# A change to a kernel

A Trainium2 kernel in raw Bass. Each change is traced through the code before it is run; then its result is given, and at the end why.

## The inputs

From the reference program:

~~~python
kernel_name = 'mk_adj_preln_d1_adj_r2_3d62bc'
_drawn_inputs = setup_inputs
def setup_inputs(seed: int=0):
    np.random.seed(seed)
    _w = jnp.asarray
    def _rec_inputs():
        import jax
        import jax.numpy as jnp
        _gk = jax.random.key(seed)
        x = 7.22e-05 + 1 * jax.random.normal(jax.random.fold_in(_gk, 1), (64, 128, 128), jnp.float32)
        _a = jax.random.bernoulli(jax.random.fold_in(_gk, 2), 0.03125, (64, 128, 128))
        _a = jnp.logical_or(_a, jnp.swapaxes(_a, -1, -2))
        _a = jnp.logical_or(_a, jnp.eye(128, dtype=bool))
        _af = _a.astype(jnp.float32)
        adj = _af
        _nm = jnp.ones((64, 128), dtype=bool)
        nodemask = jnp.where(_nm, 1.0, 0.0).astype(jnp.float32)
        return (x, adj, nodemask)
    x, adj, nodemask = _rec_inputs()
    def _L0_gnn_setup():
        import jax, jax.numpy as jnp
        import numpy as np
        B, N, D, C, L = (64, 256, 128, 128, 5)
        EDGE_P = 0.02
        def _gru_cell(m, h, w_ih, w_hh, b_ih, b_hh):
            gi = m @ w_ih.T + b_ih
            gh = h @ w_hh.T + b_hh
            i_r, i_z, i_n = jnp.split(gi, 3, axis=-1)
            h_r, h_z, h_n = jnp.split(gh, 3, axis=-1)
            r = jax.nn.sigmoid(i_r + h_r)
            z = jax.nn.sigmoid(i_z + h_z)
            n = jnp.tanh(i_n + r * h_n)
            return (1.0 - z) * n + z * h
        key = jax.random.key(seed)
        ks = jax.random.split(key, 8)
        x = jax.random.normal(ks[0], (B, N, D), dtype=jnp.float32)
        adj = (jax.random.uniform(ks[1], (B, N, N)) < EDGE_P).astype(jnp.float32)
        mask = jnp.ones((B, N), dtype=jnp.float32)
        s = 1.0 / np.sqrt(C).astype(np.float32)
        weight = jax.random.uniform(ks[2], (L, C, C), minval=-s, maxval=s, dtype=jnp.float32)
        w_ih = jax.random.uniform(ks[3], (3 * C, C), minval=-s, maxval=s, dtype=jnp.float32)
        w_hh = jax.random.uniform(ks[4], (3 * C, C), minval=-s, maxval=s, dtype=jnp.float32)
        b_ih = jax.random.uniform(ks[5], (3 * C,), minval=-s, maxval=s, dtype=jnp.float32)
        b_hh = jax.random.uniform(ks[6], (3 * C,), minval=-s, maxval=s, dtype=jnp.float32)
        return dict(x=x, adj=adj, mask=mask, weight=weight, w_ih=w_ih, w_hh=w_hh, b_ih=b_ih, b_hh=b_hh)
    _L0_gnn_all = _L0_gnn_setup()
    _L0_gnn_in = {k: v for k, v in _L0_gnn_all.items() if k in ('weight', 'w_ih', 'w_hh', 'b_ih', 'b_hh')}
    del _L0_gnn_all
    return {'x': x, 'adj': adj, 'nodemask': nodemask, 'L0_gnn_weight': _L0_gnn_in['weight'], 'L0_gnn_w_ih': _L0_gnn_in['w_ih'], 'L0_gnn_w_hh': _L0_gnn_in['w_hh'], 'L0_gnn_b_ih': _L0_gnn_in['b_ih'], 'L0_gnn_b_hh': _L0_gnn_in['b_hh']}
def setup_inputs(seed=0):
    import zlib
    import numpy as np
    out = dict(_drawn_inputs(seed))
    spreads = {}
    factors = {}
    for name, (base, spread) in spreads.items():
        noise = np.random.default_rng([zlib.crc32(name.encode()), seed]).standard_normal(out[name].shape)
        drawn = base * np.exp(spread * noise) if base else spread * noise
        out[name] = jnp.asarray(drawn.astype(out[name].dtype))
    for name, factor in factors.items():
        out[name] = (out[name] * factor).astype(out[name].dtype)
    return out
~~~

## The kernel

This version passes the check below. Lines that stand in the diff are not repeated here, as marked.

~~~python
from contextlib import ExitStack
import concourse.bass as bass
from concourse import mybir
ALU = mybir.AluOpType
ACT = mybir.ActivationFunctionType
F32 = mybir.dt.float32
F32R = mybir.dt.float32r
F16 = mybir.dt.float16
P = 128
GRAPHS = 4
COLS = GRAPHS * P
SLOTS = 4
GATES = 3
EPS = 1e-5
NAT_SCALE = 2.0 ** 11
DMA = 16
FIRST, MIDDLE, LAST = range(3)
def gnn_kernel(nc, x, adj, mask, weight_t, w_ih_t, w_hh_t, b_ih, b_hh, out):
    B, L = x.shape[0], weight_t.shape[1]
    GROUPS = B // GRAPHS
    WAVES = GROUPS // SLOTS
    ITEMS = L * SLOTS
    V = 2 * GATES * P
    KEPT = (L - 1) * SLOTS
    assert L - 1 == SLOTS
    assert x.shape[1] == P and x.shape[2] == P and GROUPS % SLOTS == 0 and L >= 3 and WAVES >= 2
    x_g = x.rearrange("(g b) n d -> g n b d", b=GRAPHS)
    adj_g = adj.rearrange("(g b) i j -> g i b j", b=GRAPHS)
    out_g = out.rearrange("(g b) n d -> g n b d", b=GRAPHS)
    with ExitStack() as ctx:
        def sb(name, shape, dt=F32):
            return ctx.enter_context(nc.sbuf_tensor(name, shape, dt))
        def bank(name):
            return ctx.enter_context(nc.psum_tensor(name, [P, COLS], F32))
        def sem(name):
            return ctx.enter_context(nc.semaphore(name))
        wt = sb("wt", [P, L, P])
        wih = sb("wih", [P, GATES * P])
        whh = sb("whh", [P, GATES * P])
        whh_hl = sb("whh_hl", [P, V], F32R)
        v_all = sb("v_all", [P, L * V], F32R)
        v_cur = sb("v_cur", [P, V], F32R)
        bih = sb("bih", [P, GATES])
        bhh = sb("bhh", [P, GATES])
        bsum = sb("bsum", [P, GATES])
        ident = sb("ident", [P, P])
        minus_half = sb("minus_half", [P, GRAPHS])
        table_in, table_out = sb("table_in", [P, 1]), sb("table_out", [P, 1])
        x_in = sb("x_in", [P, SLOTS * GRAPHS, P])
        x_res = [sb(f"x_res{s}", [P, GRAPHS, P]) for s in range(SLOTS)]
        mask_s = [sb(f"mask{s}", [P, GRAPHS]) for s in range(SLOTS)]
        adj_in = [sb(f"adj_in{s}", [P, COLS]) for s in range(SLOTS)]
        edges = [sb(f"edges{s}", [P, COLS], F16) for s in range(SLOTS)]
        hT = [sb(f"hT{s}", [P, COLS]) for s in range(SLOTS)]
# ... lines 55 to 73 stand in the diff
        ps_v = [ps_in, ps_hn, ps_z, ps_r[1], ps_out]
        w_loaded, wih_loaded, whh_loaded, b_loaded = sem("w_loaded"), sem("wih_loaded"), sem("whh_loaded"), sem("b_loaded")
        x_loaded = [sem(f"x_loaded{s}") for s in range(SLOTS)]
        adj_loaded = [sem(f"adj_loaded{s}") for s in range(SLOTS)]
        res_loaded = [sem(f"res_loaded{s}") for s in range(SLOTS)]
        stored = [sem(f"stored{s}") for s in range(SLOTS)]
        zeroed, ident_ready, bias_ready = sem("zeroed"), sem("ident_ready"), sem("bias_ready")
        whh_hi_ready, whh_lo_ready = sem("whh_hi_ready"), sem("whh_lo_ready")
        v_done, v_hi_ready, v_lo_ready = sem("v_done"), sem("v_hi_ready"), sem("v_lo_ready")
        t_done, agg_done = sem("t_done"), sem("agg_done")
        r_done, z_done, hn_done, in_done = sem("r_done"), sem("z_done"), sem("hn_done"), sem("in_done")
        nat_hi_ready, nat_lo_ready = sem("nat_hi_ready"), sem("nat_lo_ready")
        agg_hi_ready, agg_lo_ready = sem("agg_hi_ready"), sem("agg_lo_ready")
        r_ready, z_ready, n_ready = sem("r_ready"), sem("z_ready"), sem("n_ready")
        rhn_ready, pre_n_ready = sem("rhn_ready"), sem("pre_n_ready")
        diff_ready, zdiff_ready, h_ready = sem("diff_ready"), sem("zdiff_ready"), sem("h_ready")
        h_hi_ready, h_lo_ready = sem("h_hi_ready"), sem("h_lo_ready")
        v_cur_ready = sem("v_cur_ready")
        stats_ready, sums_ready, squares_ready = sem("stats_ready"), sem("sums_ready"), sem("squares_ready")
        var_ready, rstd_ready = sem("var_ready"), sem("rstd_ready")
        normed_ready, edges_ready = sem("normed_ready"), sem("edges_ready")
        h0T_hi_ready, h0T_lo_ready = sem("h0T_hi_ready"), sem("h0T_lo_ready")
        out_done, y_ready = sem("out_done"), sem("y_ready")
        def graph(t, b):
            return t[:, b * P:(b + 1) * P]
        def v_part(layer, part):
            return v_all[:, layer * V + part * V // 2:layer * V + (part + 1) * V // 2]
        def x_slot(s):
            return x_in[:, s * GRAPHS:(s + 1) * GRAPHS, :]
        def normed_slot(s):
            return normed[:, s * COLS:(s + 1) * COLS]
        def graphs(t):
            return t.rearrange("p (b c) -> p b c", b=GRAPHS)
        def item(w, layer, s):
            return w * ITEMS + layer * SLOTS + s
        def keeps(kind, s):
            return {FIRST: s >= 2, MIDDLE: True, LAST: s < 2}[kind]
        def kept(w, layer, s):
            return w * KEPT + layer * SLOTS + s
        def layers(eng, body):
            def rest(w, after):
                with eng.Fori(1, L - 1) as layer:
                    body(MIDDLE, w, layer, True, after)
                body(LAST, w, L - 1, True, after)
            body(FIRST, 0, 0, False, True)
            with eng.Fori(0, WAVES - 1) as w:
                rest(w, True)
                body(FIRST, w + 1, 0, True, True)
            rest(WAVES - 1, False)
        def finished(kind, w, s, ago):
            if kind == LAST and s >= ago:
                return w, s - ago
            if kind == FIRST and s < ago and not (isinstance(w, int) and w == 0):
                return w - 1, s + SLOTS - ago
            return None
        def entering(kind, w, s, after, ahead):
            if kind == FIRST and s + ahead < SLOTS:
                return w, s + ahead
            if kind == LAST and after and 0 <= s + ahead - SLOTS < SLOTS:
                return w + 1, s + ahead - SLOTS
            return None
        def takes_x(kind, s, after):
            return (kind == FIRST and s < SLOTS - 1) or (kind == LAST and s == SLOTS - 1 and after)
# ... lines 137 to 168 stand in the diff
        def _(pe):
            def aggregate(k, s):
                pe.wait_ge(nat_lo_ready, k + 1)
                for b in range(GRAPHS):
                    for part, nat in enumerate((nat_hi[s % 2], nat_lo[s % 2])):
                        last = nc.tensor.matmul(graph(ps_agg, b), graph(nat, b), graph(edges[s], b),
                                                start=(part == 0), stop=(part == 1))
                last.then_inc(agg_done, 1)
            def product(ps, gate, w_hl, hi, lo, start, stop):
                hi_cols, lo_cols = (slice(at, at + P) for at in (gate * P, (GATES + gate) * P))
                nc.tensor.matmul(ps[:, :], w_hl[:, hi_cols], hi[:, :], start=start, stop=False)
                nc.tensor.matmul(ps[:, :], w_hl[:, lo_cols], hi[:, :], start=False, stop=False)
                return nc.tensor.matmul(ps[:, :], w_hl[:, hi_cols], lo[:, :], start=False, stop=stop)
            def output(w, s, k_last):
                pe.wait_ge(h_ready, k_last + 1)
                if not (isinstance(w, int) and w == 0 and s == 0):
                    pe.wait_ge(y_ready, w * SLOTS + s)
                for b in range(GRAPHS):
                    last = nc.tensor.transpose(graph(ps_out, b), graph(hT[s], b), ident[:, :])
                last.then_inc(out_done, 1)
            def body(kind, w, layer, before, after):
                for s in range(SLOTS):
                    k = item(w, layer, s)
                    nxt = (s + 1) % SLOTS
                    has_next = after or kind != LAST or s < SLOTS - 1
                    if has_next:
                        if takes_x(kind, s, after):
                            gw, gs = entering(kind, w, s, after, 1)
                            pe.wait_ge(normed_ready, gw * SLOTS + gs + 1)
                        src = normed_slot(nxt) if takes_x(kind, s, after) else hT[nxt]
                        if not takes_x(kind, s, after):
                            pe.wait_ge(h_ready, k - SLOTS + 2)
                        pe.wait_ge(nat_lo_ready, k + 1)
                        if kind == FIRST:
                            pe.wait_ge(h0T_hi_ready, w * SLOTS + s + 1)
                        for b in range(GRAPHS):
                            last = nc.tensor.transpose(graph(ps_t, b), graph(src, b), ident[:, :])
                        last.then_inc(t_done, 1)
                    if kind == FIRST:
# ... lines 208 to 224 stand in the diff
                            gw, gs = entering(kind, w, s, after, 1)
                            pe.wait_ge(edges_ready, gw * SLOTS + gs + 1)
                        pe.wait_ge(agg_lo_ready, k + 1)
                        aggregate(k + 1, nxt)
                    else:
                        pe.wait_ge(agg_lo_ready, k + 1)
                    if s == 0:
                        pe.wait_ge(v_cur_ready, w * L + layer + 1)
                    ah, al = agg_hi[s % 2], agg_lo[s % 2]
                    product(ps_r[s % 2], 0, v_cur, ah, al, False, True).then_inc(r_done, 1)
                    product(ps_z, 1, v_cur, ah, al, False, True).then_inc(z_done, 1)
                    if before or s >= 1:
                        pe.wait_ge(pre_n_ready, k)
                    product(ps_in, 2, v_cur, ah, al, True, True).then_inc(in_done, 1)
                    group = finished(kind, w, s, 2)
                    if group:
                        output(*group, k - 2)
            def v_product(layer):
                nc.tensor.matmul(ps_v[layer][:, 0:GATES * P], wt[:, layer, :], wih[:, :],
                                 start=True, stop=True).then_inc(v_done, 1)
            pe.wait_ge(w_loaded, DMA)
            pe.wait_ge(wih_loaded, DMA)
            v_product(0)
            pe.wait_ge(ident_ready, 1)
            pe.wait_ge(normed_ready, 1)
# ... lines 250 to 260 stand in the diff
        @block.scalar
        def _(act):
            def nat_high(k, s, src, function, scale):
                nc.scalar.activation(nat_hi[s % 2][:, :], src, function, scale=scale).then_inc(nat_hi_ready, 1)
            def take_x(w, k, s):
                act.wait_ge(normed_ready, w * SLOTS + s + 1)
                nat_high(k, s, normed_slot(s), ACT.Relu, 1.0)
                act.wait_ge(t_done, k + 1)
                if not (isinstance(w, int) and w == 0):
                    act.wait_ge(out_done, (w - 1) * SLOTS + s + 1)
                nc.scalar.activation(hT[s][:, :], ps_t[:, :], ACT.Relu, scale=1 / NAT_SCALE)
                nc.scalar.activation(hT_hi[s][:, :], ps_t[:, :], ACT.Relu,
                                     scale=1 / NAT_SCALE).then_inc(h0T_hi_ready, 1)
            def agg_high(k, s, free):
                act.wait_ge(agg_done, k + 1)
                if free:
                    act.wait_ge(in_done, k - 1)
                nc.scalar.copy(agg_hi[s % 2][:, :], ps_agg[:, :]).then_inc(agg_hi_ready, 1)
            def tanh(k, s, free):
                act.wait_ge(pre_n_ready, k + 1)
                if free:
                    act.wait_ge(h_ready, k - 1)
                nc.scalar.activation(n_sb[s % 2][:, :], t_sb[s % 2][:, :], ACT.Tanh,
                                     bias=bih[:, 2:3]).then_inc(n_ready, 1)
            def body(kind, w, layer, before, after):
                for s in range(SLOTS):
                    k = item(w, layer, s)
                    nxt, prv, ago2 = (s + 1) % SLOTS, (s - 1) % SLOTS, (s - 2) % SLOTS
                    has_prev, has_next = before or s > 0, after or kind != LAST or s < SLOTS - 1
                    if has_next and takes_x(kind, s, after):
                        gw, gs = entering(kind, w, s, after, 1)
                        act.wait_ge(agg_done, k)
                        take_x(gw, k + 1, gs)
                    elif has_next:
                        act.wait_ge(t_done, k + 2)
                        act.wait_ge(agg_done, k)
                        nat_high(k + 1, nxt, ps_t[:, :], ACT.Copy, NAT_SCALE)
                    if has_prev:
                        tanh(k - 1, prv, before or s >= 3)
                    if keeps(kind, s):
                        act.wait_ge(h_ready, k - 1)
                        nc.scalar.copy(hT_hi[ago2][:, :], hT[ago2][:, :]).then_inc(h_hi_ready, 1)
                    if has_next:
                        agg_high(k + 1, nxt, has_prev)
                    act.wait_ge(r_done, k + 1)
                    if before or s >= 2:
                        act.wait_ge(rhn_ready, k - 1)
                    nc.scalar.activation(r_sb[s % 2][:, :], ps_r[s % 2][:, :], ACT.Sigmoid,
                                         bias=bsum[:, 0:1]).then_inc(r_ready, 1)
                    act.wait_ge(z_done, k + 1)
                    if before or s >= 2:
                        act.wait_ge(zdiff_ready, k - 1)
                    nc.scalar.activation(z_sb[s % 2][:, :], ps_z[:, :], ACT.Sigmoid,
                                         bias=bsum[:, 1:2]).then_inc(z_ready, 1)
            act.dma_start(wih[:, :], w_ih_t).then_inc(wih_loaded, DMA)
            act.dma_start(wt[:, :, :], weight_t).then_inc(w_loaded, DMA)
            act.dma_start(whh[:, :], w_hh_t).then_inc(whh_loaded, DMA)
            act.dma_start(bih[:, :], b_ih).then_inc(b_loaded, DMA)
            act.dma_start(bhh[:, :], b_hh).then_inc(b_loaded, DMA)
            act.wait_ge(zeroed, 1)
            nc.scalar.activation(table_out[:, :], table_in[:, :], ACT.Sigmoid)
            def v_high(layer):
                act.wait_ge(v_done, layer + 1)
                nc.scalar.mul(v_part(layer, 0), ps_v[layer][:, 0:GATES * P], 1 / NAT_SCALE).then_inc(v_hi_ready, 1)
            act.wait_ge(whh_loaded, DMA)
# ... lines 326 to 333 stand in the diff
            tanh(WAVES * ITEMS - 1, SLOTS - 1, True)
        @block.vector
        def _(dve):
            def edge_matrix(w, s):
                dve.wait_ge(adj_loaded[s], (w + 1) * DMA)
                if not (isinstance(w, int) and w == 0):
# ... lines 340 to 378 stand in the diff
                                               in1=nat_hi[s % 2][:, :], op0=op,
                                               op1=ALU.subtract).then_inc(nat_lo_ready, 1)
            def agg_low(k, s, free):
                dve.wait_ge(agg_hi_ready, k + 1)
                if free:
                    dve.wait_ge(in_done, k - 1)
                nc.vector.tensor_tensor(agg_lo[s % 2][:, :], ps_agg[:, :], agg_hi[s % 2][:, :].bitcast(F32),
                                        ALU.subtract).then_inc(agg_lo_ready, 1)
            def pre_n(k, s):
                dve.wait_ge(in_done, k + 1)
                dve.wait_ge(rhn_ready, k + 1)
                nc.vector.tensor_tensor(t_sb[s % 2][:, :], ps_in[:, :], t_sb[s % 2][:, :],
                                        ALU.add).then_inc(pre_n_ready, 1)
            def zdiff(k, s):
                dve.wait_ge(diff_ready, k + 1)
                dve.wait_ge(z_ready, k + 1)
                nc.vector.tensor_tensor(d_sb[s % 2][:, :], z_sb[s % 2][:, :], d_sb[s % 2][:, :],
                                        ALU.mult).then_inc(zdiff_ready, 1)
            def output(w, s):
                g = w * SLOTS + s
                dve.wait_ge(out_done, g + 1)
                dve.wait_ge(res_loaded[s], (w + 1) * 2 * DMA)
                if not (isinstance(w, int) and w == 0):
                    dve.wait_ge(stored[s], w * DMA)
                for b in range(GRAPHS):
                    last = nc.vector.scalar_tensor_tensor(out=y[s][:, b, :], in0=graph(ps_out, b),
                                                          scalar=mask_s[s][:, b:b + 1], in1=x_res[s][:, b, :],
                                                          op0=ALU.mult, op1=ALU.add)
                last.then_inc(y_ready, 1)
            def body(kind, w, layer, before, after):
                for s in range(SLOTS):
# ... lines 410 to 424 stand in the diff
                        output(*group)
                    group = entering(kind, w, s, after, 2)
# ... lines 427 to 446 stand in the diff
                        dve.wait_ge(n_ready, k - 1)
# ... lines 448 to 485 stand in the diff
                nc.gpsimd.tensor_tensor(d_sb[s % 2][:, :], hT[s][:, :], n_sb[s % 2][:, :],
                                        ALU.subtract).then_inc(diff_ready, 1)
            def update(k, s):
                pool.wait_ge(zdiff_ready, k + 1)
                nc.gpsimd.tensor_tensor(hT[s][:, :], n_sb[s % 2][:, :], d_sb[s % 2][:, :],
                                        ALU.add).then_inc(h_ready, 1)
            def low(s):
                return nc.gpsimd.tensor_tensor(hT_lo[s][:, :], hT[s][:, :], hT_hi[s][:, :].bitcast(F32), ALU.subtract)
            def take_h0(w, s):
                pool.wait_ge(h0T_hi_ready, w * SLOTS + s + 1)
                low(s).then_inc(h0T_lo_ready, 1)
            def body(kind, w, layer, before, after):
                for s in range(SLOTS):
# ... lines 499 to 506 stand in the diff
                        take_h0(*entering(kind, w, s, after, 1))
                    if keeps(kind, s):
                        pool.wait_ge(h_hi_ready, kept(w, layer, s) - 1)
# ... lines 510 to 517 stand in the diff
            nc.gpsimd.affine_select(out=ident[:, :], in_=ident[:, :], compare_op=ALU.not_equal, fill=1.0, base=0,
# ... lines 519 to 530 stand in the diff
    from concourse.bass_utils import run_bass_kernel_spmd
    lay = np.ascontiguousarray
    x, adj, nodemask = np.asarray(x), np.asarray(adj), np.asarray(nodemask)
    weight, w_ih, w_hh = np.asarray(L0_gnn_weight), np.asarray(L0_gnn_w_ih), np.asarray(L0_gnn_w_hh)
    b_ih, b_hh = np.asarray(L0_gnn_b_ih), np.asarray(L0_gnn_b_hh)
    arrays = {
        "x": lay(x),
        "adj": lay(adj),
        "mask": lay(nodemask.reshape(-1, GRAPHS, P).transpose(0, 2, 1)),
        "weight_t": lay(weight.transpose(2, 0, 1)),
        "w_ih_t": lay(w_ih.T),
        "w_hh_t": lay(w_hh.T),
        "b_ih": lay(b_ih.reshape(GATES, P).T),
        "b_hh": lay(b_hh.reshape(GATES, P).T),
    }
    nc = bacc.Bacc("TRN2", target_bir_lowering=False, num_devices=1)
    args = [nc.dram_tensor(f"in_{n}", a.shape, mybir.dt.from_np(a.dtype), kind="ExternalInput").ap()
            for n, a in arrays.items()]
    out = nc.dram_tensor("out", x.shape, F32, kind="ExternalOutput").ap()
    gnn_kernel(nc, *args, out)
    r = run_bass_kernel_spmd(nc, [{f"in_{n}": a for n, a in arrays.items()}], core_ids=[0])
    return r.results[0]["out"]
~~~

## The check

Each version is built for the chip and then run in the instruction-level simulator with its race detector on. The run must end, and the outputs must be finite and agree with the reference within bounds. A version can fail by a data race, a semaphore race, a deadlock, NaN or inf, wrong values, a read of memory that it has not written, or a refusal by the build. The simulator fills memory that was never written with NaN and refuses most reads of bytes that still belong to an earlier tile.

## Change 1, to the kernel above

~~~diff
--- before.py
+++ after.py
@@ -55,19 +55,19 @@
         hT_hi = [sb(f"hT_hi{s}", [P, COLS], F32R) for s in range(SLOTS)]
         hT_lo = [sb(f"hT_lo{s}", [P, COLS], F32R) for s in range(SLOTS)]
         y = [sb(f"y{s}", [P, GRAPHS, P]) for s in range(SLOTS)]
+        def each_slot(name, shape):
+            return [sb(f"{name}{s}", shape) for s in range(SLOTS)]
         def pair(name, dt=F32):
             return [sb(f"{name}{i}", [P, COLS], dt) for i in range(2)]
         nat_hi, nat_lo = pair("nat_hi", F16), pair("nat_lo", F16)
         agg_hi, agg_lo = pair("agg_hi", F32R), pair("agg_lo", F32R)
         r_sb, z_sb, t_sb, n_sb, d_sb = pair("r"), pair("z"), pair("t"), pair("n"), pair("d")
         normed = sb("normed", [P, SLOTS * COLS])
-        sums = sb("sums", [P, GRAPHS, 2])
-        mean = sb("mean", [P, GRAPHS])
-        rstd = sb("rstd", [P, GRAPHS])
-        stats = sb("stats", [P, GRAPHS, 6])
-        var_eps = sb("var_eps", [P, GRAPHS])
-        var_part = sb("var_part", [P, GRAPHS])
-        spread = sb("spread", [P, GRAPHS])
+        stats = each_slot("stats", [P, GRAPHS, 6])
+        sums = each_slot("sums", [P, GRAPHS, 2])
+        mean, spread, var_part = (each_slot(name, [P, GRAPHS]) for name in ("mean", "spread", "var_part"))
+        var_eps = each_slot("var_eps", [P, GRAPHS])
+        rstd = each_slot("rstd", [P, GRAPHS])
         ps_t, ps_agg, ps_out = bank("ps_t"), bank("ps_agg"), bank("ps_out")
         ps_r = [bank("ps_r0"), bank("ps_r1")]
         ps_z, ps_hn, ps_in = bank("ps_z"), bank("ps_hn"), bank("ps_in")
@@ -137,32 +137,39 @@
         block = ctx.enter_context(nc.Block())
         @block.sync
         def _(sp):
-            def load(w, s):
-                g = w * SLOTS + s
-                sp.dma_start(x_slot(s), x_g[g]).then_inc(x_loaded[s], DMA)
-                sp.dma_start(graphs(adj_in[s][:, :]), adj_g[g]).then_inc(adj_loaded[s], DMA)
-            def wave(w, before, after):
+            def load_x(w, s):
+                sp.dma_start(x_slot(s), x_g[w * SLOTS + s]).then_inc(x_loaded[s], DMA)
+            def load_adj(w, s):
+                sp.dma_start(graphs(adj_in[s][:, :]), adj_g[w * SLOTS + s]).then_inc(adj_loaded[s], DMA)
+            def load(w):
                 for s in range(SLOTS):
-                    g = w * SLOTS + s
-                    if before:
-                        sp.wait_ge(y_ready, (w - 1) * SLOTS + s + 1)
-                    sp.wait_ge(x_loaded[s], (w + 1) * DMA)
-                    sp.dma_start(x_res[s][:, :, :], x_slot(s)).then_inc(res_loaded[s], DMA)
-                    sp.dma_start(mask_s[s][:, :], mask[g]).then_inc(res_loaded[s], DMA)
-                    if after:
-                        sp.wait_ge(normed_ready, w * SLOTS + s + 1)
-                        sp.wait_ge(edges_ready, w * SLOTS + s + 1)
-                        sp.wait_ge(res_loaded[s], (w + 1) * 2 * DMA)
-                        load(w + 1, s)
+                    sp.wait_ge(normed_ready, (w - 1) * SLOTS + s + 1)
+                    sp.wait_ge(edges_ready, (w - 1) * SLOTS + s + 1)
+                    sp.wait_ge(res_loaded[s], w * 2 * DMA)
+                    load_x(w, s)
+                    load_adj(w, s)
+            def residual(w, s):
+                sp.wait_ge(x_loaded[s], (w + 1) * DMA)
+                sp.dma_start(x_res[s][:, :, :], x_slot(s)).then_inc(res_loaded[s], DMA)
+                sp.dma_start(mask_s[s][:, :], mask[w * SLOTS + s]).then_inc(res_loaded[s], DMA)
+            def wave_end(w, after):
                 for s in range(SLOTS):
                     sp.wait_ge(y_ready, w * SLOTS + s + 1)
                     sp.dma_start(out_g[w * SLOTS + s], y[s][:, :, :]).then_inc(stored[s], DMA)
+                    if after:
+                        residual(w + 1, s)
+            for s in range(0, SLOTS, 2):
+                for do in (load_x, load_adj):
+                    do(0, s)
+                    do(0, s + 1)
             for s in range(SLOTS):
-                load(0, s)
-            wave(0, False, True)
-            with sp.Fori(1, WAVES - 1) as w:
-                wave(w, True, True)
-            wave(WAVES - 1, True, False)
+                residual(0, s)
+            load(1)
+            with sp.Fori(0, WAVES - 2) as w:
+                wave_end(w, True)
+                load(w + 2)
+            wave_end(WAVES - 2, True)
+            wave_end(WAVES - 1, False)
             for s in range(SLOTS):
                 sp.wait_ge(stored[s], WAVES * DMA)
         @block.tensor
@@ -208,17 +215,22 @@
                         pe.wait_ge(h0T_lo_ready, w * SLOTS + s + 1)
                         if not before and s == 0:
                             pe.wait_ge(whh_lo_ready, 1)
-                            pe.wait_ge(v_lo_ready, L)
                     else:
                         pe.wait_ge(h_lo_ready, kept(w, layer - 1, s + 1))
                     if before or s >= 2:
                         pe.wait_ge(r_ready, k - 1)
+                    elif s == 1:
+                        pe.wait_ge(v_lo_ready, ps_v.index(ps_r[1]) + 1)
                     product(ps_r[s % 2], 0, whh_hl, hT_hi[s], hT_lo[s], True, False)
                     if before or s >= 1:
                         pe.wait_ge(z_ready, k)
+                    else:
+                        pe.wait_ge(v_lo_ready, ps_v.index(ps_z) + 1)
                     product(ps_z, 1, whh_hl, hT_hi[s], hT_lo[s], True, False)
                     if before or s >= 1:
                         pe.wait_ge(rhn_ready, k)
+                    else:
+                        pe.wait_ge(v_lo_ready, ps_v.index(ps_hn) + 1)
                     product(ps_hn, 2, whh_hl, hT_hi[s], hT_lo[s], True, True).then_inc(hn_done, 1)
                     if has_next:
                         if takes_x(kind, s, after):
@@ -250,11 +262,12 @@
             for b in range(GRAPHS):
                 last = nc.tensor.transpose(graph(ps_t, b), graph(normed, b), ident[:, :])
             last.then_inc(t_done, 1)
-            for layer in range(1, L - 1):
+            for layer in range(1, 3):
                 v_product(layer)
             pe.wait_ge(edges_ready, 1)
             aggregate(0, 0)
-            v_product(L - 1)
+            for layer in range(3, L):
+                v_product(layer)
             layers(pe, body)
             for s in (SLOTS - 2, SLOTS - 1):
                 output(WAVES - 1, s, item(WAVES - 1, L - 1, s))
@@ -326,8 +339,10 @@
             nc.scalar.copy(whh_hl[:, 0:V // 2], whh[:, :]).then_inc(whh_hi_ready, 1)
             v_high(0)
             take_x(0, 0, 0)
+            for layer in range(1, 3):
+                v_high(layer)
             agg_high(0, 0, False)
-            for layer in range(1, L):
+            for layer in range(3, L):
                 v_high(layer)
             act.wait_ge(bias_ready, 1)
             layers(act, body)
@@ -340,39 +355,37 @@
                     dve.wait_ge(agg_done, item(w - 1, L - 1, s) + 1)
                 nc.vector.tensor_scalar(edges[s][:, :], adj_in[s][:, :], 0.0, None,
                                         ALU.not_equal).then_inc(edges_ready, 1)
-            def statistics(w, s):
+            def statistics(w, s, i):
                 for slot in (s,) if isinstance(s, int) else range(SLOTS):
                     dve.wait_ge(x_loaded[slot], (w + 1) * DMA)
                 for b in range(GRAPHS):
-                    last = nc.vector.bn_stats(stats[:, b, :], x_graph(s, b))
+                    last = nc.vector.bn_stats(stats[i][:, b, :], x_graph(s, b))
                 last.then_inc(stats_ready, 1)
-            def norm_sums(w, s):
+            def norm_sums(w, s, i):
                 dve.wait_ge(stats_ready, w * SLOTS + s + 1)
-                nc.vector.tensor_tensor(sums[:, :, :], stats[:, :, 1:3], stats[:, :, 4:6], ALU.add)
-                nc.vector.tensor_tensor(spread[:, :], stats[:, :, 1], stats[:, :, 4],
+                nc.vector.tensor_tensor(sums[i][:, :, :], stats[i][:, :, 1:3], stats[i][:, :, 4:6], ALU.add)
+                nc.vector.tensor_tensor(spread[i][:, :], stats[i][:, :, 1], stats[i][:, :, 4],
                                         ALU.subtract).then_inc(sums_ready, 1)
-            def norm_squares(w, s):
+            def norm_squares(w, s, i):
                 dve.wait_ge(sums_ready, w * SLOTS + s + 1)
-                nc.vector.tensor_scalar(mean[:, :], sums[:, :, 0], 0.5, None, ALU.mult)
-                nc.vector.tensor_scalar(var_part[:, :], sums[:, :, 1], 1 / P / NAT_SCALE ** 2, EPS / NAT_SCALE ** 2,
-                                        ALU.mult, ALU.add)
-                nc.vector.scalar_tensor_tensor(out=spread[:, :], in0=spread[:, :], scalar=0.25 / NAT_SCALE ** 2, in1=spread[:, :],
-                                               op0=ALU.mult, op1=ALU.mult).then_inc(squares_ready, 1)
-            def variance(w, s):
+                nc.vector.tensor_scalar(mean[i][:, :], sums[i][:, :, 0], 0.5, None, ALU.mult)
+                nc.vector.tensor_scalar(var_part[i][:, :], sums[i][:, :, 1], 1 / P / NAT_SCALE ** 2,
+                                        EPS / NAT_SCALE ** 2, ALU.mult, ALU.add)
+                nc.vector.scalar_tensor_tensor(out=spread[i][:, :], in0=spread[i][:, :], scalar=0.25 / NAT_SCALE ** 2,
+                                               in1=spread[i][:, :], op0=ALU.mult, op1=ALU.mult).then_inc(squares_ready, 1)
+            def variance(w, s, i):
                 dve.wait_ge(squares_ready, w * SLOTS + s + 1)
-                nc.vector.tensor_tensor(var_eps[:, :], var_part[:, :], spread[:, :], ALU.add).then_inc(var_ready, 1)
-            def normalise(w, s):
+                nc.vector.tensor_tensor(var_eps[i][:, :], var_part[i][:, :], spread[i][:, :],
+                                        ALU.add).then_inc(var_ready, 1)
+            def normalise(w, s, i):
                 dve.wait_ge(rstd_ready, w * SLOTS + s + 1)
                 for b in range(GRAPHS):
                     last = nc.vector.tensor_scalar(normed[:, bass.ds(s * COLS + b * P, P)], x_graph(s, b),
-                                                   mean[:, b:b + 1], rstd[:, b:b + 1], ALU.subtract, ALU.mult)
+                                                   mean[i][:, b:b + 1], rstd[i][:, b:b + 1], ALU.subtract, ALU.mult)
                 last.then_inc(normed_ready, 1)
             def x_graph(s, b):
                 return x_flat[:, bass.ds(s * COLS + b * P, P)]
             x_flat = x_in[:, :, :].rearrange("p g c -> p (g c)")
-            def norm(w, s):
-                for step in (statistics, norm_sums, norm_squares, variance, normalise):
-                    step(w, s)
             def nat_low(k, s, src, op, scalar):
                 dve.wait_ge(nat_hi_ready, k + 1)
                 nc.vector.scalar_tensor_tensor(out=nat_lo[s % 2][:, :], in0=src, scalar=scalar,
@@ -410,15 +423,14 @@
                     k = item(w, layer, s)
                     nxt, prv = (s + 1) % SLOTS, (s - 1) % SLOTS
                     has_prev, has_next = before or s > 0, after or kind != LAST or s < SLOTS - 1
-                    if has_prev:
-                        pre_n(k - 1, prv)
                     if takes_x(kind, s, after):
                         nat_low(k + 1, nxt, normed_slot(nxt), ALU.max, 0.0)
                     elif has_next:
                         nat_low(k + 1, nxt, ps_t[:, :], ALU.mult, NAT_SCALE)
+                    if has_prev:
+                        pre_n(k - 1, prv)
                     if s == 0:
-                        if not before:
-                            dve.wait_ge(v_lo_ready, L)
+                        dve.wait_ge(v_lo_ready, L if before else 1)
                         nc.vector.tensor_copy(v_cur[:, :], v_all[:, bass.ds(layer * V, V)]).then_inc(v_cur_ready, 1)
                     group = finished(kind, w, s, 3)
                     if group:
@@ -427,20 +439,22 @@
                     if group:
                         edge_matrix(*group)
                     if not before and s < 2:
-                        norm(0, s + 2)
-                    if kind != FIRST and after and s == 1:
-                        normalise(w + 1, layer - 1)
-                    turn = kind != FIRST and after and s == 0
-                    if turn:
-                        statistics(w + 1, layer - 1)
+                        normalise(0, s + 2, s + 2)
+                    group = (w + 1, layer - 1, 0) if kind != FIRST and after else None
+                    if group and s == 2:
+                        normalise(*group)
+                    if s != 1:
+                        group = None
+                    if group:
+                        statistics(*group)
                     if has_prev:
                         zdiff(k - 1, prv)
-                    if turn:
-                        norm_sums(w + 1, layer - 1)
+                    if group:
+                        norm_sums(*group)
                     if has_next:
                         agg_low(k + 1, nxt, has_prev)
-                    if turn:
-                        norm_squares(w + 1, layer - 1)
+                    if group:
+                        norm_squares(*group)
                     dve.wait_ge(r_ready, k + 1)
                     dve.wait_ge(hn_done, k + 1)
                     if before or s >= 2:
@@ -448,38 +462,53 @@
                     nc.vector.scalar_tensor_tensor(out=t_sb[s % 2][:, :], in0=ps_hn[:, :], scalar=bhh[:, 2:3],
                                                    in1=r_sb[s % 2][:, :], op0=ALU.add,
                                                    op1=ALU.mult).then_inc(rhn_ready, 1)
-                    if turn:
-                        variance(w + 1, layer - 1)
+                    if group:
+                        variance(*group)
             def v_low(layer):
                 dve.wait_ge(v_hi_ready, layer + 1)
                 nc.vector.scalar_tensor_tensor(out=v_part(layer, 1), in0=ps_v[layer][:, 0:GATES * P],
                                                scalar=1 / NAT_SCALE, in1=v_part(layer, 0).bitcast(F32),
                                                op0=ALU.mult, op1=ALU.subtract).then_inc(v_lo_ready, 1)
-            norm(0, 0)
+            def whh_low():
+                dve.wait_ge(whh_hi_ready, 1)
+                nc.vector.tensor_tensor(whh_hl[:, V // 2:V], whh[:, :], whh_hl[:, 0:V // 2].bitcast(F32),
+                                        ALU.subtract).then_inc(whh_lo_ready, 1)
+            def norm(s):
+                for step in (statistics, norm_sums, norm_squares, variance):
+                    step(0, s, s)
+            norm(0)
+            norm(1)
+            normalise(0, 0, 0)
             edge_matrix(0, 0)
+            normalise(0, 1, 1)
             nat_low(0, 0, normed_slot(0), ALU.max, 0.0)
-            dve.wait_ge(whh_hi_ready, 1)
-            nc.vector.tensor_tensor(whh_hl[:, V // 2:V], whh[:, :], whh_hl[:, 0:V // 2].bitcast(F32),
-                                    ALU.subtract).then_inc(whh_lo_ready, 1)
-            v_low(0)
-            norm(0, 1)
+            whh_low()
+            for layer in range(3):
+                v_low(layer)
+            edge_matrix(0, 1)
             agg_low(0, 0, False)
-            edge_matrix(0, 1)
-            for layer in range(1, L):
-                v_low(layer)
             dve.wait_ge(b_loaded, 2 * DMA)
             nc.vector.tensor_tensor(bsum[:, :], bih[:, :], bhh[:, :], ALU.add).then_inc(bias_ready, 1)
+            for layer in range(3, L):
+                v_low(layer)
+            norm(2)
+            norm(3)
             layers(dve, body)
-            pre_n(WAVES * ITEMS - 1, SLOTS - 1)
-            output(WAVES - 1, SLOTS - 3)
-            output(WAVES - 1, SLOTS - 2)
-            zdiff(WAVES * ITEMS - 1, SLOTS - 1)
-            output(WAVES - 1, SLOTS - 1)
+            k, s = WAVES * ITEMS - 1, SLOTS - 1
+            pre_n(k, s)
+            output(WAVES - 1, s - 2)
+            dve.wait_ge(n_ready, k + 1)
+            nc.vector.tensor_tensor(d_sb[s % 2][:, :], hT[s][:, :], n_sb[s % 2][:, :], ALU.subtract).then_inc(diff_ready, 1)
+            zdiff(k, s)
+            dve.wait_ge(zdiff_ready, k + 1)
+            nc.vector.tensor_tensor(hT[s][:, :], n_sb[s % 2][:, :], d_sb[s % 2][:, :], ALU.add).then_inc(h_ready, 1)
+            output(WAVES - 1, s - 1)
+            output(WAVES - 1, s)
         @block.gpsimd
         def _(pool):
-            def root(w, s):
+            def root(w, s, i):
                 pool.wait_ge(var_ready, w * SLOTS + s + 1)
-                nc.gpsimd.tensor_tensor(rstd[:, :], var_eps[:, :], minus_half[:, :],
+                nc.gpsimd.tensor_tensor(rstd[i][:, :], var_eps[i][:, :], minus_half[:, :],
                                         ALU.pow).then_inc(rstd_ready, 1)
             def difference(k, s):
                 pool.wait_ge(n_ready, k + 1)
@@ -499,8 +528,6 @@
                     k = item(w, layer, s)
                     prv = (s - 1) % SLOTS
                     has_prev = before or s > 0
-                    if not before and s < 2:
-                        root(0, s + 2)
                     if has_prev:
                         difference(k - 1, prv)
                     if takes_x(kind, s, after):
@@ -510,8 +537,8 @@
                         low((s - 2) % SLOTS).then_inc(h_lo_ready, 1)
                     if has_prev:
                         update(k - 1, prv)
-                    if kind != FIRST and after and s == 0:
-                        root(w + 1, layer - 1)
+                    if kind != FIRST and after and s == 1:
+                        root(w + 1, layer - 1, 0)
             nc.gpsimd.memset(table_in[:, :], 0.0).then_inc(zeroed, 1)
             nc.gpsimd.memset(ident[:, :], 0.0).then_inc(zeroed, 1)
             pool.wait_ge(zeroed, 2)
@@ -519,12 +546,12 @@
                                     pattern=[[-1, P]], channel_multiplier=1).then_inc(ident_ready, 1)
             nc.gpsimd.memset(minus_half[:, :], -0.5).then_inc(zeroed, 1)
             pool.wait_ge(zeroed, 3)
-            root(0, 0)
+            root(0, 0, 0)
+            root(0, 1, 1)
             take_h0(0, 0)
-            root(0, 1)
+            root(0, 2, 2)
+            root(0, 3, 3)
             layers(pool, body)
-            difference(WAVES * ITEMS - 1, SLOTS - 1)
-            update(WAVES * ITEMS - 1, SLOTS - 1)
 def kernel(x, adj, nodemask, L0_gnn_weight, L0_gnn_w_ih, L0_gnn_w_hh, L0_gnn_b_ih, L0_gnn_b_hh):
     import numpy as np
     import concourse.bacc as bacc
~~~

### Trace

1. Hunks in order.
- Buffers: `stats`, `sums`, `mean`, `spread`, `var_part`, `var_eps`, `rstd` become four copies each.
- SP: loads and residual copies are reordered (`x_loaded`, `adj_loaded`, `res_loaded`, `stored`).
- PE body: one `v_lo_ready >= L` wait becomes waits per bank (`ps_r[1]`, `ps_z`, `ps_hn`).
- PE prologue: `v_product(3)` and `v_product(4)` both follow `aggregate(0, 0)`.
- ACT prologue: `v_high(1..2)` moves before `agg_high(0,0)`.
- DVE norm functions take an index `i`.
- DVE body: `nat_low` moves before `pre_n`, the `v_lo_ready` wait changes, statistics move to s=1 and `normalise` to s=2.
- DVE prologue is reordered. The tail now does the last difference and update on DVE (`diff_ready`, `h_ready`).
- Pool: `root` takes an index and moves, and the tail `difference`/`update` are removed.

2. Constants: 16 groups, WAVES=4, L=5, ITEMS=20, so items run k=0..79. The new copies add three times (24+8+5·4)·4 = 208 bytes, 624 bytes per partition. That growth is small.

3. SP. `load(1)` waits for `normed_ready` 1..4 and `edges_ready` 1..4. DVE gives these in wave 0's FIRST body: `normalise(0, s + 2, s + 2)` at s=0,1, and edge matrices two ahead. `res_loaded[s] >= 32` is met by `residual(0, s)`. `Fori(0, 2)` then runs wave_end(0), load(2), wave_end(1), load(3). Load(2) waits for `res_loaded` 64, met by two residuals of 32. Then `wave_end(2, True)` and `wave_end(3, False)` finish. Could DVE starve? Layer 1 of wave 1 wants all x of wave 2. That load follows y_ready 4, produced at wave 1 FIRST s=2, which is earlier. `residual(w + 1, s)` overwrites `x_res[s]` after `y_ready` for wave w, its last reader. Each refill of x_in follows both `normed_ready` and `res_loaded`, so it has no live reader.

4. PSUM banks holding V products. `ps_v = [ps_in, ps_hn, ps_z, ps_r[1], ps_out]`. The first body waits for v_lo 3 before `ps_z`, v_lo 2 before `ps_hn`, and v_lo 4 before `ps_r[1]` at s=1. `ps_r[0]` holds no V. For `ps_in` at s=0, `v_cur_ready` 1 comes after `dve.wait_ge(v_lo_ready, L if before else 1)`, so v_low(0) has read it. `ps_out` is first reused in wave 0's output. Layer 1's `v_cur_ready`, behind `v_lo_ready >= 5`, precedes that on PE.

5. Prologue deadlock? DVE's `agg_low(0,0)` needs ACT's `agg_high`, which follows v_high(1..2). Those need v_done 3, issued by PE before it waits for `edges_ready`. DVE's v_low(3..4) needs v_high(3..4), which comes before ACT's `bias_ready` wait. Pool's `root(0,2,2)` needs var_ready 3 from `norm(2)`, which waits on nothing from Pool. The chain has no cycle.

6. Norm in the loop. At s=1 of layer l DVE runs statistics through `variance`. Pool's `root(w + 1, layer - 1, 0)` ends its s=1 body, after an `update` that DVE's earlier zdiff feeds. At s=2 `normalise` waits for `rstd_ready`. The next variance write of `var_eps[0]` follows that wait, so Pool's read is over. Slot 0 is normalised at layer 1 s=2, its use is at LAST s=3. Slot 3 is normalised at LAST s=2 and used at the next FIRST s=2. Copies 0 to 3 in wave 0 are written and read under matching indices.

7. `nat_low` before `pre_n`. For item k+1 it needs ACT's nat_high, which needs t_done k+2 and agg_done k. PE transposes at the start of body k after h_ready k-2. ACT's wait for `pre_n_ready` follows its nat_high, so nothing loops back. The overwrite of nat_lo is covered by agg_done k. `v_cur` is still overwritten after `pre_n(k - 1)`, whose `in_done` k ends PE's reads.

8. Tail, `diff_ready`. Pool now increments it for items 0..78 and DVE for item 79. Are these ordered? `zdiff(78)` in DVE body 79 waits for `diff_ready` 79, so all Pool increments are in before DVE's. This one is ordered.

9. Tail, buffers. DVE writes `d_sb[1]`. Its former reader is Pool's `update(77)`, which gives h_ready 78. DVE waits for `n_ready` 80, and ACT's tanh(79) waited `act.wait_ge(h_ready, k - 1)`, that is 78. So the buffer write is ordered.

10. Tail, `h_ready`. Pool increments it through `update(78)` (value 79) and DVE now adds the 80th with `hT[3]`. Is DVE's increment behind Pool's update(78)? Every DVE wait after zdiff(78) is needed:
- `r_ready` 80, `hn_done` 80, `n_ready` 78: PE and ACT sources; PE body 79 waits for r_ready 78, z_ready 79, rhn_ready 79 and has no transposition for a next item (`has_next` is false).
- `in_done` 80: PE waits for pre_n_ready 79.
- `out_done` 14 for `output(3, 1)`: PE's `output(..., 77)` waits for h_ready 78 and y_ready 13.
- `n_ready` 80: ACT waits for pre_n_ready 80 and h_ready 78. `keeps(LAST, 3)` is false, so there is no further h_ready wait.
- `zdiff_ready` 80: DVE's own.
None reaches h_ready 79. In the removed form Pool did both updates on one queue.

11. Consequence. PE's tail `output(WAVES - 1, s, ...)` waits for `h_ready` 79 for slot 2. With 78 Pool increments landed, either Pool's update(78) or DVE's final add can be the 79th. If DVE's arrives first, PE transposes `hT[2]` while Pool's update of it is unfinished. The Trainium skill states that engines run in parallel and synchronise only through semaphores. In usual timing Pool's update, started at zdiff(78), beats rhn, pre_n, tanh and three DVE operations. The values would then be right, yet the order is unproved.

12. Remaining operands: the tail's last difference and update on DVE are SBUF F32 elementwise operations from partition 0, which DVE can run. The final wait for 80 is met only by both increments.

13. Weighing: allocation, loads, banks and prologue close. The single open place is `h_ready`, shared by two unordered engines, whose wait at 79 can be met by different increments. A detector that checks order would report a semaphore race, with the data race on `hT[2]` only a consequence. The residual doubt is whether it accepts the comfortable timing. The forecast is a semaphore race.

Verdict before the run: it fails with a semaphore race (chance of passing: 17 in 100).

### Result

The version failed with a semaphore race.

~~~text
SemaphoreRace: DVE (I-2719) increments semaphore 145:h_ready from 79 to 80 and is not ordered after PE (I-1425)'s wait for it >= 79, which can be met by Pool (I-3008) (incremented it to 79) and also by this update: on hardware the wait may pass after either.
~~~

## Trying a fix

Steps 10 and 11 found this: the DVE tail add raises `h_ready` from 79 to 80 unordered after Pool's 79th, so PE's wait for 79 may count either. DVE must wait for `h_ready >= k`, with k = 79, before that add.

~~~diff
--- before.py
+++ after.py
@@ -501,4 +501,5 @@
             nc.vector.tensor_tensor(d_sb[s % 2][:, :], hT[s][:, :], n_sb[s % 2][:, :], ALU.subtract).then_inc(diff_ready, 1)
             zdiff(k, s)
+            dve.wait_ge(h_ready, k)
             dve.wait_ge(zdiff_ready, k + 1)
             nc.vector.tensor_tensor(hT[s][:, :], n_sb[s % 2][:, :], d_sb[s % 2][:, :], ALU.add).then_inc(h_ready, 1)
~~~

Pool alone can supply 79, so the DVE increment now follows every increment that PE's wait counts. No loop arises: Pool's `update(78)` needs `zdiff_ready` 79, which DVE gives in body 79 before its tail. DVE already orders its `diff_ready` increment through `zdiff(78)`. The remaining risk is a later fault that the stopped run hid, which seems small because the message came from the last item. Chance of passing: 91 in 100.

The patched version passed the check.

The run confirms that Pool's 79 increments before DVE's add satisfy the check; the patched version was not run on a chip. The patch cures the fault and keeps the last difference and update on DVE. It gives up one overlap: the last add on `hT[3]`, which needs nothing from `update(78)`, now waits for it. The printed tail shows no other place to mend: `diff_ready` is already ordered through `zdiff(78)`.

## Why change 1 failed

The deciding rule behind the message: where another engine's increment could meet a wait that does not count it, it must be ordered after that wait or after the increments that the wait counted. Before the change Pool's queue raised the whole count in order.

On a chip the order is unenforced: the Trainium skill's architecture page says engines synchronise only through semaphores. PE could transpose `hT[2]` before Pool finishes it. Such wrong values were not run.

The trace in hindsight. The forecast was right. Steps 10 and 11 decided it and hold: the first found no tail wait on DVE that reaches the needed count, and the second drew the two possible increments. The run of the failing version shows that the doubt in step 13 was unfounded: the detector did not accept comfortable timing.

Step 3 is loose in one detail: the first two counts of `normed_ready` and of `edges_ready` come from DVE's prologue, not from the FIRST body. Step 10's list is not complete. Among the waits it leaves out are `z_ready` 80 in the tail `zdiff`, whose ACT producer waits for `z_done` 80 and `zdiff_ready` 78; `res_loaded[1]` and `stored[1]` in `output(3, 1)`, which come from SP; and PE's `h_lo_ready` 64, raised by Pool before `update(76)`. None of them closes the gap.

Step 11's "usual timing" was an estimate; the message shows Pool's increment first but no margin. The same step's read of a half-updated `hT[2]` was not run, and the wait added in the patched version rules it out.

To carry over. When increments of a counting semaphore move to another engine, check each wait against each increment that it does not count but that could meet it: that increment must be ordered after the wait or after the increments that the wait counted, or else go to a semaphore of its own.
